# Node phase: projection, link and logit work reordered on the tensor and scalar engines, and the first bf16 part of xr produced by the scalar engine

A Trainium2 kernel in raw Bass, reviewed for correctness before it was run.

## The reference

~~~python
import numpy as np
import jax
import jax.numpy as jnp
def _softmax(x, axis=-1):
    return jax.nn.softmax(x, axis=axis)
def _gelu(x):
    return jax.nn.gelu(x, approximate=True)
def _silu(x):
    return jax.nn.silu(x)
def _sigmoid(x):
    return jax.nn.sigmoid(x)
def _layernorm(x, axis=-1, eps=1e-05):
    m = jnp.mean(x, axis=axis, keepdims=True)
    v = jnp.var(x, axis=axis, keepdims=True)
    return (x - m) / jnp.sqrt(v + eps)
def _scatter_add(tgt, idx, src, axis=0):
    return tgt.at[idx].add(src)
def _segment_sum(src, seg, n):
    return jax.ops.segment_sum(src, seg, n)
kernel_name = 'mk_gnn_ffn_d1_gnn_r16_8f972c'
def setup_inputs(seed: int=0):
    np.random.seed(seed)
    _w = jnp.asarray
    def _rec_inputs():
        import jax
        import jax.numpy as jnp
        _gk = jax.random.key(seed)
        x = -8.776e-05 + 1 * jax.random.normal(jax.random.fold_in(_gk, 1), (1250, 256), jnp.float32)
        src = jax.random.randint(jax.random.fold_in(_gk, 2), (40000,), 0, 1250, jnp.int32)
        dst = jnp.minimum((1250 * jax.random.uniform(jax.random.fold_in(_gk, 3), (40000,)) ** 2.0).astype(jnp.int32), 19999)
        _o = jnp.argsort(dst, stable=True)
        src = src[_o]
        dst = dst[_o]
        return (x, src, dst)
    x, src, dst = _rec_inputs()
    def _L0_gnn_setup():
        import jax, jax.numpy as jnp
        import numpy as np
        N, E, IN_DIM, HEADS, HEAD_DIM = (1250, 20000, 256, 4, 64)
        OUT_DIM = HEADS * HEAD_DIM
        NEG_SLOPE = 0.2
        LN_EPS = 1e-05
        SM_EPS = 1e-16
        def _gatv2_block(x, edge_index, W_l, W_r, att, bias, gamma, beta):
            src, dst = (edge_index[0], edge_index[1])
            xl = (x @ W_l).reshape(N, HEADS, HEAD_DIM)
            xr = (x @ W_r).reshape(N, HEADS, HEAD_DIM)
            e = xl[src] + xr[dst]
            e = jnp.where(e >= 0, e, NEG_SLOPE * e)
            score = jnp.einsum('ehd,hd->eh', e, att)
            m = jax.ops.segment_max(score, dst, num_segments=N)
            m = jnp.where(jnp.isfinite(m), m, 0.0)
            ex = jnp.exp(score - m[dst])
            denom = jax.ops.segment_sum(ex, dst, num_segments=N)
            alpha = ex / (denom[dst] + SM_EPS)
            agg = jax.ops.segment_sum(alpha[:, :, None] * xl[src], dst, num_segments=N)
            out = agg.reshape(N, OUT_DIM) + bias
            h = jax.nn.elu(out) + x
            mu = jnp.mean(h, axis=-1, keepdims=True)
            var = jnp.mean(jnp.square(h - mu), axis=-1, keepdims=True)
            return (h - mu) * jax.lax.rsqrt(var + LN_EPS) * gamma + beta
        key = jax.random.key(seed)
        ks = jax.random.split(key, 9)
        s = 1.0 / np.sqrt(IN_DIM)
        return {'x': jax.random.normal(ks[0], (N, IN_DIM), jnp.float32), 'edge_index': jax.random.randint(ks[1], (2, E), 0, N, jnp.int32), 'W_l': jax.random.normal(ks[2], (IN_DIM, OUT_DIM), jnp.float32) * s, 'W_r': jax.random.normal(ks[3], (IN_DIM, OUT_DIM), jnp.float32) * s, 'att': jax.random.normal(ks[4], (HEADS, HEAD_DIM), jnp.float32) * s, 'bias': jnp.zeros((OUT_DIM,), jnp.float32), 'gamma': jnp.ones((OUT_DIM,), jnp.float32), 'beta': jnp.zeros((OUT_DIM,), jnp.float32)}
    _L0_gnn_all = _L0_gnn_setup()
    _L0_gnn_in = {k: v for k, v in _L0_gnn_all.items() if k in ('W_l', 'W_r', 'att', 'bias', 'gamma', 'beta')}
    del _L0_gnn_all
    def _L0_ffn_setup():
        import jax, jax.numpy as jnp
        import numpy as np
        D_IN, D_HID, D_OUT = (256, 512, 256)
        N_EXPERTS, TOP_K = (64, 2)
        B, S = (8, 256)
        key = jax.random.key(seed)
        ks = jax.random.split(key, 8)
        scale_in = 1.0 / np.sqrt(D_IN)
        scale_hid = 1.0 / np.sqrt(D_HID)
        return {'x': jax.random.normal(ks[0], (B, S, D_IN), dtype=jnp.float32), 'Wr': jax.random.uniform(ks[1], (D_IN, N_EXPERTS), jnp.float32, -scale_in, scale_in), 'br': jax.random.uniform(ks[2], (N_EXPERTS,), jnp.float32, -scale_in, scale_in), 'W1': jax.random.uniform(ks[3], (N_EXPERTS, D_IN, D_HID), jnp.float32, -scale_in, scale_in), 'b1': jax.random.uniform(ks[4], (N_EXPERTS, D_HID), jnp.float32, -scale_in, scale_in), 'W2': jax.random.uniform(ks[5], (N_EXPERTS, D_HID, D_OUT), jnp.float32, -scale_hid, scale_hid), 'b2': jax.random.uniform(ks[6], (N_EXPERTS, D_OUT), jnp.float32, -scale_hid, scale_hid)}
    _L0_ffn_all = _L0_ffn_setup()
    _L0_ffn_in = {k: v for k, v in _L0_ffn_all.items() if k in ('Wr', 'br', 'W1', 'b1', 'W2', 'b2')}
    del _L0_ffn_all
    return {'x': x, 'src': src, 'dst': dst, 'L0_gnn_W_l': _L0_gnn_in['W_l'], 'L0_gnn_W_r': _L0_gnn_in['W_r'], 'L0_gnn_att': _L0_gnn_in['att'], 'L0_gnn_bias': _L0_gnn_in['bias'], 'L0_gnn_gamma': _L0_gnn_in['gamma'], 'L0_gnn_beta': _L0_gnn_in['beta'], 'L0_ffn_Wr': _L0_ffn_in['Wr'], 'L0_ffn_br': _L0_ffn_in['br'], 'L0_ffn_W1': _L0_ffn_in['W1'], 'L0_ffn_b1': _L0_ffn_in['b1'], 'L0_ffn_W2': _L0_ffn_in['W2'], 'L0_ffn_b2': _L0_ffn_in['b2']}
def reference(x, src, dst, L0_gnn_W_l, L0_gnn_W_r, L0_gnn_att, L0_gnn_bias, L0_gnn_gamma, L0_gnn_beta, L0_ffn_Wr, L0_ffn_br, L0_ffn_W1, L0_ffn_b1, L0_ffn_W2, L0_ffn_b2):
    import jax
    import jax.numpy as jnp
    def _L0_gnn_ref(x, edge_index, W_l, W_r, att, bias, gamma, beta):
        import jax, jax.numpy as jnp
        import numpy as np
        N, E, IN_DIM, HEADS, HEAD_DIM = (1250, 20000, 256, 4, 64)
        OUT_DIM = HEADS * HEAD_DIM
        NEG_SLOPE = 0.2
        LN_EPS = 1e-05
        SM_EPS = 1e-16
        def _gatv2_block(x, edge_index, W_l, W_r, att, bias, gamma, beta):
            src, dst = (edge_index[0], edge_index[1])
            xl = (x @ W_l).reshape(N, HEADS, HEAD_DIM)
            xr = (x @ W_r).reshape(N, HEADS, HEAD_DIM)
            e = xl[src] + xr[dst]
            e = jnp.where(e >= 0, e, NEG_SLOPE * e)
            score = jnp.einsum('ehd,hd->eh', e, att)
            m = jax.ops.segment_max(score, dst, num_segments=N)
            m = jnp.where(jnp.isfinite(m), m, 0.0)
            ex = jnp.exp(score - m[dst])
            denom = jax.ops.segment_sum(ex, dst, num_segments=N)
            alpha = ex / (denom[dst] + SM_EPS)
            agg = jax.ops.segment_sum(alpha[:, :, None] * xl[src], dst, num_segments=N)
            out = agg.reshape(N, OUT_DIM) + bias
            h = jax.nn.elu(out) + x
            mu = jnp.mean(h, axis=-1, keepdims=True)
            var = jnp.mean(jnp.square(h - mu), axis=-1, keepdims=True)
            return (h - mu) * jax.lax.rsqrt(var + LN_EPS) * gamma + beta
        return _gatv2_block(x, edge_index, W_l, W_r, att, bias, gamma, beta)
    def _L0_ffn_ref(x, Wr, br, W1, b1, W2, b2):
        import jax, jax.numpy as jnp
        import numpy as np
        D_IN, D_HID, D_OUT = (256, 512, 256)
        N_EXPERTS, TOP_K = (64, 2)
        B, S = (8, 256)
        Bx, Sx, D = x.shape
        xf = x.reshape(-1, D)
        T = xf.shape[0]
        E = Wr.shape[1]
        logits = xf @ Wr + br
        topk_logits, topk_idx = jax.lax.top_k(logits, TOP_K)
        gates = jax.nn.softmax(topk_logits, axis=1)
        combine = jnp.zeros((T, E), xf.dtype).at[jnp.arange(T)[:, None], topk_idx].add(gates)
        out = jnp.zeros((T, W2.shape[-1]), xf.dtype)
        for e in range(E):
            h = jax.nn.relu(xf @ W1[e] + b1[e])
            y = h @ W2[e] + b2[e]
            out = out + combine[:, e:e + 1] * y
        return out.reshape(Bx, Sx, -1)
    edge_index = jnp.stack([src, dst])
    x = x + _L0_gnn_ref(_layernorm(x, axis=-1), edge_index, L0_gnn_W_l, L0_gnn_W_r, L0_gnn_att, L0_gnn_bias, L0_gnn_gamma, L0_gnn_beta)
    x = x + _L0_ffn_ref(_layernorm(x, axis=-1)[None], L0_ffn_Wr, L0_ffn_br, L0_ffn_W1, L0_ffn_b1, L0_ffn_W2, L0_ffn_b2)[0]
    return x
_drawn_inputs = setup_inputs
def setup_inputs(seed=0):
    import zlib
    import numpy as np
    out = dict(_drawn_inputs(seed))
    spreads = {'L0_gnn_bias': (0.0, 0.1), 'L0_gnn_gamma': (1.0, 0.2), 'L0_gnn_beta': (0.0, 0.1)}
    factors = {'L0_gnn_W_r': 3.145, 'L0_ffn_b1': 8.0, 'L0_ffn_b2': 6.185}
    for name, (base, spread) in spreads.items():
        noise = np.random.default_rng([zlib.crc32(name.encode()), seed]).standard_normal(out[name].shape)
        drawn = base * np.exp(spread * noise) if base else spread * noise
        out[name] = jnp.asarray(drawn.astype(out[name].dtype))
    for name, factor in factors.items():
        out[name] = (out[name] * factor).astype(out[name].dtype)
    return out
~~~

## The kernel before

This version passed the check below.

Parts that the change does not touch are left out, as marked.

~~~python
from contextlib import ExitStack
import numpy as np
import concourse.bass as bass
from concourse import mybir
ALU = mybir.AluOpType
ACT = mybir.ActivationFunctionType
AX_X = mybir.AxisListType.X
F32 = mybir.dt.float32
BF16 = mybir.dt.bfloat16
I32 = mybir.dt.int32
P = 128
N, D = 1250, 256
DX = D + 4
E = 40000
HEADS, HD = 4, 64
NW = -(-N // P)
NREM = N - (NW - 1) * P
NPAD = NW * P
TILES = -(-E // P)
U = 5
CH = 3
NI = -(-(TILES + NW - 1) // (2 * U * CH)) * 2 * U * CH
CI = NI // CH
STEPS = NI // U
ROWS = TILES + 1
EPAD = ROWS * P - E
BIG = 1e30
WPAD = 8
SLOPE = 0.2
LN_EPS = 1e-5
SM_EPS = 1e-16
NE, HID, TOPK = 64, 512, 2
KC, HC = D // P, HID // P
CAP = 96
RING = 16
GR, AHEAD = 3, 1
EARLY = 7
XR, YR = RING // 2, RING // 4
AR = 3
OVB = (N * TOPK) // CAP
SLOTS = (NE + OVB) * CAP
class Chain:
    def __init__(self, eng, sem):
        self.eng, self.sem, self.n = eng, sem, 0
    def __call__(self, ins):
        ins.then_inc(self.sem, 1)
        self.n += 1
        return self.n
    def then(self, ins):
        self(ins)
        self.eng.wait_ge(self.sem, self.n)
def col(ap, *sizes):
    shape = list(ap.shape)
    for s in sizes:
        ap = ap.unsqueeze(len(shape))
        shape.append(s)
    return ap.broadcast_to(shape)
def load_weights(eng, W1, W2, w1, w2, w_in, q, e):
    eng.dma_start(w1[q][:, :, :], W1[bass.ds(e, 1), :, :].rearrange("e (p c) n -> (e p) c n", c=KC)).then_inc(w_in[q], 16)
# ... lines 60 to 66 left out
def load_windows(pe, regs, wrow, s):
    pe.load(regs, wrow[0:1, bass.ds(s, 1), 0:U].rearrange("o s u -> o (s u)"))
    return [pe.snap(x, min_val=0, max_val=NW - 1) for x in regs]
def gnn_moe(nc, x, src, dst, Wl, Wr, att, bias, gamma, beta, Rw, Rb, W1, b1, W2, b2, out):
    with ExitStack() as ctx:
        def sb(name, shape, dt=F32):
            return ctx.enter_context(nc.sbuf_tensor(name, shape, dt))
        def dram(name, shape, dt=F32):
            return nc.dram_tensor(name, shape, dt, kind="Internal").ap()
        def sem(name):
            return ctx.enter_context(nc.semaphore(name))
        srcp = dram("srcp", [ROWS, P], I32)
        dstp = dram("dstp", [ROWS, P], I32)
        xl_tab = dram("xl_tab", [NPAD, DX])
        gathered_d = dram("gathered_d", [STEPS, P, U * D])
        rel_d = dram("rel_d", [NI + 2 * U, P], BF16)
        xs_d = dram("xs_d", [SLOTS, D])
        ys_d = dram("ys_d", [SLOTS, D])
        ident = sb("ident", [P, P])
        prow = sb("prow", [P, 1])
        iota32 = sb("iota32", [P, P])
# ... lines 88 to 95 left out
        def esb(name, shape, dt=F32):
            return edges.enter_context(nc.sbuf_tensor(name, shape, dt, side="right"))
        REL = esb("REL", [P, NI])
        wrow = esb("wrow", [1, STEPS, WPAD], I32)
        A = esb("A", [P, NI, HEADS])
        R = [esb(f"R{b}", [P, U * D]) for b in range(AR)]
        with ExitStack() as graph:
            def gsb(name, shape, dt=F32):
                return graph.enter_context(nc.sbuf_tensor(name, shape, dt))
            iotai = gsb("iotai", [P, NI], I32)
            xr3 = gsb("xr3", [P, NW * 3 * DX], BF16)
            attb = gsb("attb", [P, D])
            S = gsb("S", [P, NI + U, HEADS])
            srcI = gsb("srcI", [P, NI + 3 * U], I32)
            valid = gsb("valid", [CI, CH, P])
            gd = gsb("gd", [CI, CH, P])
            pen = gsb("pen", [CI, CH * HEADS * P + 1])
            go_on = gsb("go_on", [CI, CH * HEADS * P + 1])
            masked = gsb("masked", [CI, CH, P])
            ends = gsb("ends", [CI, 2, CH, P])
# ... lines 116 to 118 left out
            G = [gsb(f"G{g}", [P, U, DX]) for g in range(GR)]
# ... lines 120 to 123 left out
        for q in range(RING):
            w1.append(ctx.enter_context(nc.sbuf_tensor(f"w1_{q}", [P, KC, HID], F32)))
            w2.append(ctx.enter_context(nc.sbuf_tensor(f"w2_{q}", [P, HC, D], F32)))
        with nc.psum_tensor("agg", [P, NW * D], F32) as agg:
# ... lines 128 to 139 left out
def node_phase(nc, v):
    (x, src, dst, Wl, Wr, att, bias, gamma, beta, srcp, dstp, xl_tab, rel_d, ident, prow, iota32, iotai,
     xs, xn, xr3, attb, bg, S, REL, srcI, wrow, valid, gd) = (v[k] for k in (
         "x src dst Wl Wr att bias gamma beta srcp dstp xl_tab rel_d ident prow iota32 iotai "
         "xs xn xr3 attb bg S REL srcI wrow valid gd").split())
    pen, go_on, masked, ends, ends_pen, through, through_pen, G, gathered = (
        v[k] for k in "pen go_on masked ends ends_pen through through_pen G gathered".split())
    with ExitStack() as ctx:
        def sb(name, shape, dt=F32):
            return ctx.enter_context(nc.sbuf_tensor(name, shape, dt))
        def sem(name):
            return ctx.enter_context(nc.semaphore(name))
        Wlr = sb("Wlr", [P, KC, 2 * D])
        pad = sb("pad", [1, 2, EPAD], I32)
        lastd = sb("lastd", [P, CH], I32)
# ... lines 155 to 170 left out
        rstd = sb("rstd", [P, NW])
        xnT = sb("xnT", [P, KC, NPAD])
        xlr = sb("xlr", [P, NW, 2, DX])
        Watt = sb("Watt", [P, KC, 2 * HEADS])
        watp = sb("watp", [P, KC, 2 * D])
        rem = sb("rem", [P, 2, DX])
        cut = sb("cut", [CI, CH, P])
        pen1 = sb("pen1", [CI, CH, P])
        go_on1 = sb("go_on1", [CI, CH, P])
        link = sb("link", [HEADS, NI + 1])
        solid = sb("solid", [HEADS, NI])
# ... lines 182 to 184 left out
        dstT = sb("dstT", [CI, CH, P], I32)
        srcF = sb("srcF", [CI, CH, P])
        dstF = sb("dstF", [CI, CH, P])
        clampd = sb("clampd", [CI, CH, P])
        relm = sb("relm", [CI, CH, P])
        rel16 = sb("rel16", [CI, CH, P], BF16)
        psT = ctx.enter_context(nc.psum_tensor("psT", [P, 2, 512], F32))
        psX = ctx.enter_context(nc.psum_tensor("psX", [P, 2, 512], F32))
        psI = ctx.enter_context(nc.psum_tensor("psI", [P, 512], F32))
        psJ = ctx.enter_context(nc.psum_tensor("psJ", [P, 512], F32))
        psE = ctx.enter_context(nc.psum_tensor("psE", [P, 2, 512], F32))
        x_in, w_in, c_in, pad_set, tables, last_in, items_in, xl_out = map(sem, (
            "x_in", "w_in", "c_in", "pad_set", "tables", "last_in", "items_in", "xl_out"))
        consts, dv, rooted, normed, xT_ps, xT_sb, proj, xlr_sb, before_set, t_ps, t_set, rel_set, rel_ps = map(
            sem, ("consts", "dv_node", "rooted", "normed", "xT_ps", "xT_sb", "proj", "xlr_sb",
                  "before_set", "t_ps", "t_set", "rel_set", "rel_ps"))
        gd_set, srcI_set, ends_ps, linked, link_ps, cut_set, by_head, lin_sb = map(
            sem, ("gd_set", "srcI_set", "ends_ps", "linked", "link_ps", "cut_set", "by_head", "lin_sb"))
        iotas, zeroed = sem("iotas"), sem("zeroed")
        rel16_set, rel_out = sem("rel16_set"), sem("rel_out")
        var_set, proj_lin, watt_set = sem("var_set"), sem("proj_lin"), sem("watt_set")
        block = ctx.enter_context(nc.Block())
        @block.sync
        def _(sp):
            sp.wait_ge(zeroed, 1)
            sp.dma_start(xs[:, 0:NW - 1, :], x[0:(NW - 1) * P, :].rearrange("(w p) f -> p w f", p=P)).then_inc(x_in, 16)
            sp.dma_start(xs[0:NREM, NW - 1, :], x[(NW - 1) * P:N, :]).then_inc(x_in, 16)
            sp.dma_start(Wlr[:, :, 0:D], Wl.rearrange("(c p) n -> p c n", p=P)).then_inc(w_in, 16)
            sp.dma_start(Wlr[:, :, D:2 * D], Wr.rearrange("(c p) n -> p c n", p=P)).then_inc(w_in, 16)
            sp.wait_ge(rel16_set, 1)
            sp.dma_start(rel_d[0:NI, :].rearrange("(c k) e -> k c e", c=CH), rel16[:, :, :]).then_inc(rel_out, 16)
            sp.dma_start(rel_d[NI:NI + 2 * U, :], rel16[0:2 * U, 0, :]).then_inc(rel_out, 16)
            sp.wait_ge(lin_sb, 1)
            sp.wait_ge(xlr_sb, NW // 2)
            sp.dma_start(xl_tab.rearrange("(w p) f -> p w f", p=P), xlr[:, :, 0, :]).then_inc(xl_out, 16)
            sp.wait_ge(rel_out, 32)
        @block.scalar
        def _(act):
            for i, (tab, a) in enumerate(((srcp, src), (dstp, dst))):
                flat = tab.rearrange("t e -> (t e)")
                act.dma_start(flat[0:E].rearrange("(a b) -> a b", a=16), a.rearrange("(a b) -> a b", a=16)).then_inc(tables, 16)
                act.wait_ge(pad_set, 2)
                act.dma_start(flat[E:E + EPAD].rearrange("(a b) -> a b", a=1), pad[0:1, i, :]).then_inc(tables, 16)
            act.wait_ge(tables, 64)
            act.wait_ge(zeroed, 2)
            for c in range(CH):
                n = min(P, TILES - c * P)
                act.dma_start(lastd[0:n, c:c + 1], dstp[c * P:c * P + n, P - 1:P],
                              allow_slow_non_contiguous=True).then_inc(last_in, 16)
            act.dma_start(attb[:, :], att.rearrange("h d -> (h d)").unsqueeze(0).broadcast_to([P, D])).then_inc(c_in, 16)
            for i, a in enumerate((bias, gamma, beta)):
                act.dma_start(bg[:, i, :], a.unsqueeze(0).broadcast_to([P, D])).then_inc(c_in, 16)
            act.wait_ge(var_set, 1)
            nc.scalar.activation(std[:, :], rstd[:, :], ACT.Sqrt).then_inc(rooted, 1)
            for i in range(NW // 2):
                act.wait_ge(xT_ps, i + 1)
                nc.scalar.copy(xnT[:, :, 2 * i * P:(2 * i + 2) * P].rearrange("p c (w q) -> p w c q", q=P),
                               psT[:, i % 2, :].rearrange("p (w c q) -> p w c q", w=2, c=KC)).then_inc(xT_sb, 1)
            act.wait_ge(proj_lin, 1)
            nc.scalar.copy(xlr[:, :, :, D:DX], psT[:, 0, 0:2 * HEADS * NW].rearrange("p (w j h) -> p w j h", w=NW, j=2)
                           ).then_inc(lin_sb, 1)
            for j in range(2):
                for i in range(NW // 2):
                    n = j * (NW // 2) + i
                    act.wait_ge(proj, n + 1)
                    nc.scalar.copy(xlr[:, 2 * i:2 * i + 2, j, 0:D], psX[:, n % 2, :].rearrange("p (w f) -> p w f", w=2)
                                   ).then_inc(xlr_sb, 1)
            for n, (one, each) in enumerate(((pen1, pen), (go_on1, go_on))):
                act.wait_ge(cut_set, n + 1)
                nc.scalar.copy(each[:, 0:CH * HEADS * P].rearrange("p (c h e) -> p c h e", c=CH, h=HEADS),
                               one[:, :, :].unsqueeze(2).broadcast_to([CI, CH, HEADS, P])).then_inc(by_head, 1)
            act.wait_ge(by_head, 2)
            act.wait_ge(c_in, 64)
        @block.gpsimd
        def _(g):
            nc.gpsimd.memset(ident[:, :], 0.0).then_inc(consts, 1)
            nc.gpsimd.memset(pad[:, 0, :], 0).then_inc(pad_set, 1)
            nc.gpsimd.memset(pad[:, 1, :], NPAD - 1).then_inc(pad_set, 1)
            g.wait_ge(consts, 1)
            nc.gpsimd.affine_select(out=ident[:, :], in_=ident[:, :], compare_op=ALU.not_equal, fill=1.0, base=0,
                                    pattern=[[-1, P]], channel_multiplier=1).then_inc(consts, 1)
            nc.gpsimd.iota(iotai[:, :], pattern=[[1, NI]], base=0, channel_multiplier=0).then_inc(iotas, 1)
            nc.gpsimd.iota(kcol_i[:, :], pattern=[[CI, CH]], base=0, channel_multiplier=1).then_inc(iotas, 1)
            nc.gpsimd.iota(pcol_i[:, :], pattern=[[P, CH]], base=0, channel_multiplier=1).then_inc(iotas, 1)
            g.wait_ge(t_set, 1)
            g.wait_ge(tables, 64)
# ... lines 271 to 280 left out
        def _(pe):
            pe.wait_ge(consts, 2)
            pe.wait_ge(before_set, 1)
            for c in range(CH):
                nc.tensor.matmul(psI[0:1, 0:NI], ones[:, :], before[:, c, :], start=(c == 0), stop=(c == CH - 1))
            for m in range(CH):
                for c in range(CH):
                    last = nc.tensor.matmul(psJ[0:CI, m:m + 1], before[:, c, m * CI:(m + 1) * CI], ones[:, :],
                                            start=(c == 0), stop=(c == CH - 1))
            last.then_inc(t_ps, 1)
            pe.wait_ge(normed, NW)
            for i in range(NW // 2):
                if i >= 2:
                    pe.wait_ge(xT_sb, i - 1)
                for w in range(2):
                    for c in range(KC):
                        q = (w * KC + c) * P
                        last = nc.tensor.transpose(psT[:, i % 2, q:q + P], xn[:, 2 * i + w, c * P:(c + 1) * P], ident[:, :])
                last.then_inc(xT_ps, 1)
            pe.wait_ge(xT_sb, NW // 2)
            pe.wait_ge(w_in, 32)
            pe.wait_ge(watt_set, 1)
            for w in range(NW):
                for c in range(KC):
                    last = nc.tensor.matmul(psT[:, 0, w * 2 * HEADS:(w + 1) * 2 * HEADS], xnT[:, c, w * P:(w + 1) * P],
                                            Watt[:, c, :], start=(c == 0), stop=(c == KC - 1))
            last.then_inc(proj_lin, 1)
            for j in range(2):
                for i in range(NW // 2):
                    n = j * (NW // 2) + i
                    if n >= 2:
                        pe.wait_ge(xlr_sb, n - 1)
                    for w in range(2 * i, 2 * i + 2):
                        for c in range(KC):
                            last = nc.tensor.matmul(psX[:, n % 2, (w % 2) * D:(w % 2 + 1) * D], xnT[:, c, w * P:(w + 1) * P],
                                                    Wlr[:, c, j * D:(j + 1) * D], start=(c == 0), stop=(c == KC - 1))
                    last.then_inc(proj, 1)
                if j == 0:
                    for k, a in enumerate((srcF, relm)):
                        pe.wait_ge(rel_set, k + 1)
                        for c in range(CH):
                            last = nc.tensor.transpose(psE[:, k, c * CI:(c + 1) * CI], a[:, c, :], ident[0:CI, 0:CI])
                        last.then_inc(rel_ps, 1)
                    pe.wait_ge(gd_set, 1)
                    for k, e in ((0, 0), (1, P - 1)):
                        for c in range(CH):
                            last = nc.tensor.transpose(psI[0:HEADS, c * CI:(c + 1) * CI] if k == 0 else psJ[0:HEADS, c * CI:(c + 1) * CI],
                                                       gd[:, c, e:e + 1].broadcast_to([CI, HEADS]), ident[0:CI, 0:CI])
                    last.then_inc(ends_ps, 1)
            pe.wait_ge(linked, 1)
            for j in range(2):
                for c in range(CH):
                    q = (j * CH + c) * HEADS
                    last = nc.tensor.transpose(psI[0:CI, q:q + HEADS], link[:, c * CI + j:(c + 1) * CI + j],
                                               ident[0:HEADS, 0:HEADS])
            last.then_inc(link_ps, 1)
        @block.vector
        def _(dve):
            c = Chain(dve, dv)
            nc.vector.memset(xs[:, :, :], 0.0).then_inc(zeroed, 1)
            nc.vector.memset(lastd[:, :], 1 << 20).then_inc(zeroed, 1)
            c(nc.vector.memset(ones[:, :], 1.0))
            c(nc.vector.memset(S[:, :, :], 0.0))
            dve.wait_ge(consts, 2)
            dve.wait_ge(iotas, 3)
            c(nc.vector.tensor_copy(prow[:, :], pcol_i[:, 0:1]))
            c(nc.vector.tensor_copy(iota32[:, :], iotai[:, 0:P]))
            c(nc.vector.tensor_copy(iotak[:, :], iotai[:, :]))
            c(nc.vector.tensor_copy(kcol[:, :], kcol_i[:, :]))
            c(nc.vector.tensor_copy(pcol[:, :], pcol_i[:, :]))
            dve.wait_ge(last_in, 48)
            c.then(nc.vector.tensor_scalar(lastd[:, :], lastd[:, :], 7, None, ALU.logical_shift_right))
# ... lines 353 to 371 left out
            dve.wait_ge(t_ps, 1)
            c.then(nc.vector.tensor_tensor(wrf[:, :], iotak[0:1, :], psI[0:1, 0:NI], ALU.subtract))
            c.then(nc.vector.tensor_scalar(wrow[:, :, 0:U], wrf[:, :].rearrange("o (s u) -> o s u", u=U), float(NW - 1), None, ALU.min))
            c.then(nc.vector.tensor_tensor(wcol[:, :], kcol[:, :], psJ[0:CI, 0:CH], ALU.subtract))
            c.then(nc.vector.tensor_scalar(wcol[:, :], wcol[:, :], float(NW - 1), float(P), ALU.min, ALU.mult))
            nc.vector.tensor_scalar(tcol_i[:, :], psJ[0:CI, 0:CH], float(ROWS - 1), None, ALU.min).then_inc(t_set, 1)
            dve.wait_ge(c_in, 64)
            dve.wait_ge(w_in, 32)
            c.then(nc.vector.tensor_tensor(watp[:, :, :].rearrange("p c (j f) -> p (c j) f", j=2),
                                           Wlr[:, :, :].rearrange("p c (j f) -> p (c j) f", j=2),
                                           attb[:, :].unsqueeze(1).broadcast_to([P, 2 * KC, D]), ALU.mult))
            c.then(nc.vector.tensor_reduce(Watt[:, :, :], watp[:, :, :].rearrange("p c (h d) -> p c h d", d=HD), AX_X, ALU.add))
            nc.vector.tensor_scalar(Watt[:, :, :], Watt[:, :, :], SLOPE, None, ALU.mult).then_inc(watt_set, 1)
            c.then(nc.vector.tensor_scalar(attb[:, :], attb[:, :], 1.0 - SLOPE, None, ALU.mult))
            dve.wait_ge(items_in, 16 * 2 * CH)
            nc.vector.tensor_copy(srcF[:, :, :], srcT[:, :, :]).then_inc(rel_set, 1)
            c.then(nc.vector.tensor_copy(dstF[:, :, :], dstT[:, :, :]))
            for j in range(CH):
# ... lines 390 to 392 left out
            c.then(nc.vector.tensor_tensor(valid[:, :, :], clampd[:, :, :], dstF[:, :, :], ALU.is_equal))
            c.then(nc.vector.scalar_tensor_tensor(out=relm[:, :, :], in0=dstF[:, :, :], scalar=1.0, in1=valid[:, :, :],
                                                  op0=ALU.add, op1=ALU.mult))
            nc.vector.tensor_scalar(relm[:, :, :], relm[:, :, :], -1.0, None, ALU.add).then_inc(rel_set, 1)
            dve.wait_ge(rel_set, 2)
            nc.vector.tensor_copy(rel16[:, :, :], relm[:, :, :]).then_inc(rel16_set, 1)
            for j in range(CH):
                last = nc.vector.tensor_scalar(gd[:, j, :], clampd[:, j, :], wcol[:, j:j + 1], None, ALU.add)
                c(last) if j < CH - 1 else last.then_inc(gd_set, 1)
            dve.wait_ge(rel_ps, 1)
            nc.vector.tensor_copy(srcI[:, 0:NI], psE[:, 0, 0:NI]).then_inc(srcI_set, 1)
            c(nc.vector.memset(srcI[:, NI:NI + 3 * U], 0))
            dve.wait_ge(rel_ps, 2)
            c(nc.vector.tensor_copy(REL[:, 0:NI], psE[:, 1, 0:NI]))
            dve.wait_ge(gd_set, 1)
            V = nc.vector
            c(V.memset(cut[:, :, :], 1.0))
            c(V.memset(link[:, :], 0.0))
            c(V.memset(pen[:, CH * HEADS * P:CH * HEADS * P + 1], -BIG))
            c(V.memset(go_on[:, CH * HEADS * P:CH * HEADS * P + 1], 0.0))
            c(V.tensor_scalar(masked[:, :, :], valid[:, :, :], -1.0, 3 * BIG, ALU.add, ALU.mult))
            dve.wait_ge(ends_ps, 1)
            c(V.tensor_copy(ends_gd[:, 0, :], psI[0:HEADS, 0:NI]))
            c(V.tensor_copy(ends_gd[:, 1, :], psJ[0:HEADS, 0:NI]))
            dve.wait_ge(dv, c.n)
            c(V.tensor_tensor(cut[:, :, 1:P], gd[:, :, 1:P], gd[:, :, 0:P - 1], ALU.not_equal))
            V.tensor_tensor(link[:, 1:NI], ends_gd[:, 0, 1:NI], ends_gd[:, 1, 0:NI - 1], ALU.is_equal).then_inc(linked, 1)
            c(V.tensor_tensor(solid[:, :], ends_gd[:, 0, :], ends_gd[:, 1, :], ALU.is_equal))
            dve.wait_ge(dv, c.n)
            dve.wait_ge(linked, 1)
            V.tensor_scalar(pen1[:, :, :], cut[:, :, :], -BIG, None, ALU.mult).then_inc(cut_set, 1)
            V.tensor_scalar(go_on1[:, :, :], cut[:, :, :], 0.0, None, ALU.is_equal).then_inc(cut_set, 1)
            c(V.tensor_tensor(through[:, 0, :], link[:, 0:NI], solid[:, :], ALU.mult))
            c(V.tensor_tensor(through[:, 1, :], link[:, 1:NI + 1], solid[:, :], ALU.mult))
            dve.wait_ge(link_ps, 1)
            c(V.tensor_copy(linkc[:, :, :], psI[0:CI, 0:2 * CH * HEADS].rearrange(
                "p (j c h) -> p j c h", j=2, c=CH)[:, :, :, 0]))
            dve.wait_ge(dv, c.n)
            c(V.tensor_scalar(through_pen[:, :, :], through[:, :, :], -1.0, BIG, ALU.add, ALU.mult))
            for j, e in ((0, 0), (1, P - 1)):
                for k in range(CH):
                    c(V.tensor_scalar(ends[:, j, k, :], gd[:, k, :], gd[:, k, e:e + 1], linkc[:, j, k:k + 1],
                                      ALU.is_equal, ALU.mult))
            dve.wait_ge(dv, c.n)
            c.then(V.tensor_scalar(ends_pen[:, :, :, :], ends[:, :, :, :], -1.0, BIG, ALU.add, ALU.mult))
            for i in range(NW // 2):
                xr = xlr[:, 2 * i:2 * i + 2, 1, :]
                part = [xr3[:, 6 * i * DX:6 * (i + 1) * DX].rearrange("p (w j f) -> p w j f", w=2, j=3)[:, :, j, :] for j in range(3)]
                dve.wait_ge(xlr_sb, NW // 2 + i + 1)
                c.then(V.tensor_copy(part[0], xr))
                c.then(V.tensor_tensor(rem[:, :, :], xr, part[0], ALU.subtract))
                c.then(V.tensor_copy(part[1], rem[:, :, :]))
                c(V.tensor_tensor(part[2], rem[:, :, :], part[1], ALU.subtract))
            dve.wait_ge(dv, c.n)
def score_phase(nc, v):
    xs_d, ys_d, G, gathered = (v[k] for k in "xs_d ys_d G gathered".split())
    xl_tab, gathered_d, rel_d, prow, xr3, attb, S, srcI, wrow = (
        v[k] for k in "xl_tab gathered_d rel_d prow xr3 attb S srcI wrow".split())
    BODY = 6
    assert STEPS % BODY == 0
    with ExitStack() as ctx:
        def sb(name, shape, dt=F32):
            return ctx.enter_context(nc.sbuf_tensor(name, shape, dt))
        def sem(name):
            return ctx.enter_context(nc.semaphore(name))
# ... lines 458 to 462 left out
        MT = sb("MT", [P, 2, U * P], BF16)
        psE = [ctx.enter_context(nc.psum_tensor(f"psE{b}", [P, 3 * 512], F32)) for b in range(2)]
# ... lines 465 to 502 left out
        def _(sp):
            def load_rel(b, s):
                sp.dma_start(relb[b][:, :], rel_d[bass.ds(s * U, U), :].rearrange("(o u) e -> o (u e)", o=1)
                             .broadcast_to([P, U * P])).then_inc(rel_in[b], 16)
            def clear(of, lo, n):
                sp.dma_start(of.rearrange("(b s) f -> s b f", s=CAP)[:, bass.ds(lo, n), :],
                             zslot[:, :].unsqueeze(1).broadcast_to([CAP, n, D])).then_inc(zout, 16)
            def step(s, b, r, n):
                sp.wait_ge(onehot, s + 1)
# ... lines 512 to 529 left out
        def _(pe):
            pe.sem_inc(expanded, 2)
            regs = [pe.alloc_register(f"window{u}") for u in range(U)]
            def expand(s, b, r, n):
# ... lines 534 to 536 left out
                for u in range(U):
                    w = ws[u]
                    for j in range(3):
                        last = nc.tensor.matmul(psE[b][:, u * D:(u + 1) * D], MT[:, b, u * P:(u + 1) * P],
                                                xr3[:, bass.ds(w * (3 * DX) + j * DX, D)],
                                                start=(j == 0), stop=(j == 2))
                    q = U * D + u * HEADS
                    for j in range(3):
                        last = nc.tensor.matmul(psE[b][:, q:q + HEADS], MT[:, b, u * P:(u + 1) * P],
                                                xr3[:, bass.ds(w * (3 * DX) + j * DX + D, HEADS)],
                                                start=(j == 0), stop=(j == 2))
                last.then_inc(expanded, 1)
            steps(pe, expand)
        @block.scalar
        def _(act):
            act.sem_inc(leaked, 1)
            def copy_idx(r, s):
                nc.scalar.copy(idx[:, r, :], srcI[:, bass.ds(s * U, U)]).then_inc(idx_set, 1)
            def leak(s, b, r, n):
                act.wait_ge(summed, s + GR + 1)
# ... lines 557 to 561 left out
        def _(dve):
# ... lines 563 to 568 left out
            def weight(b, s):
                dve.wait_ge(leaked, s + 1)
                nc.vector.tensor_tensor(leaky[:, b, :].rearrange("p (u f) -> p u f", u=U),
                                        leaky[:, b, :].rearrange("p (u f) -> p u f", u=U),
                                        attb[:, :].unsqueeze(1).broadcast_to([P, U, D]), ALU.mult).then_inc(weighted, 1)
            def dot(b, s):
                dve.wait_ge(weighted, s + 1)
                nc.vector.tensor_reduce(S[:, bass.ds(s * U, U), :], leaky[:, b, :].rearrange("p (u h d) -> p u h d", u=U, h=HEADS),
                                        AX_X, ALU.add).then_inc(scored, 1)
            def step(i, j):
# ... lines 579 to 584 left out
                nc.vector.tensor_tensor(esum[:, b, :].rearrange("p (u f) -> p u f", u=U),
                                        psE[b][:, 0:U * D].rearrange("p (u f) -> p u f", u=U), G[r][:, :, 0:D], ALU.add)
                nc.vector.tensor_tensor(lin[:, bass.ds(s * U, U), :], psE[b][:, U * D:U * DX].rearrange("p (u h) -> p u h", u=U),
                                        G[r][:, :, D:DX], ALU.add).then_inc(summed, 1)
                dot(1 - b, s)
            build_onehot(0, 16)
# ... lines 591 to 599 left out
def softmax_phase(nc, v):
    ident, S, A, gathered_d, R, loaded = (v[k] for k in "ident S A gathered_d R loaded".split())
    pen, go_on, masked, ends, ends_pen, through, through_pen = (
        v[k] for k in "pen go_on masked ends ends_pen through through_pen".split())
    with ExitStack() as ctx:
        def sb(name, shape, dt=F32):
            return ctx.enter_context(nc.sbuf_tensor(name, shape, dt))
        def sem(name):
            return ctx.enter_context(nc.semaphore(name))
        full = [CI, CH, HEADS, P]
        T = sb("T", full)
# ... lines 611 to 615 left out
        psS = [ctx.enter_context(nc.psum_tensor(f"psS{c}", [P, 512], F32)) for c in range(CH)]
        psR = [ctx.enter_context(nc.psum_tensor(f"psR{j}", [P, 512], F32)) for j in range(2)]
        psC = ctx.enter_context(nc.psum_tensor("psC", [P, 512], F32))
# ... lines 619 to 631 left out
        def _(pe):
            for c in range(CH):
                for h in range(HEADS):
                    last = nc.tensor.transpose(psS[c][0:CI, h * P:(h + 1) * P], S[:, U + c * CI:U + (c + 1) * CI, h], ident[:, :])
                last.then_inc(scores_ps, 1)
            for r in range(2):
                for j, (scan, e) in enumerate(((fwd, P - 1), (bwd, 0))):
                    for c in range(CH):
                        pe.wait_ge(scanned[j], r * CH + c + 1)
                        last = nc.tensor.transpose(psR[j][0:HEADS, c * CI:(c + 1) * CI], scan[:, c, :, e], ident[0:CI, 0:CI])
                    last.then_inc(rows_ps[j], 1)
                for j in range(2):
# ... lines 644 to 665 left out
        def _(dve):
            c = Chain(dve, dv)
            V = nc.vector
            def by_head(mark):
                return mark.unsqueeze(1).broadcast_to([CI, HEADS, P])
            def chunk(a, k):
# ... lines 672 to 727 left out
def aggregate_phase(nc, v):
    (gathered_d, iota32, A, REL, wrow, bg, xs, xn, R, loaded, agg, W1, W2, w1, w2, w_in) = (
        v[k] for k in "gathered_d iota32 A REL wrow bg xs xn R loaded agg W1 W2 w1 w2 w_in".split())
    with ExitStack() as ctx:
        def sb(name, shape, dt=F32):
            return ctx.enter_context(nc.sbuf_tensor(name, shape, dt))
        def sem(name):
            return ctx.enter_context(nc.semaphore(name))
        msg = [sb(f"msg{b}", [P, U * D]) for b in range(AR)]
        M = [sb(f"M32_{b}", [P, U * P]) for b in range(AR)]
# ... lines 738 to 794 left out
        def _(dve):
            V = nc.vector
# ... lines 797 to 812 left out
def route_phase(nc, v):
# ... lines 814 to 816 left out
    GROUPS = (range(0, 6), range(6, NW))
    B1W = 512 // NE
    MORE = -(-N // CAP) - 1
    PARTS = ((0, 0, 2), (0, 2, 5), (0, 5, B1W), (1, B1W, NW))
    with ExitStack() as ctx:
        def sb(name, shape, dt=F32):
            return ctx.enter_context(nc.sbuf_tensor(name, shape, dt))
        def sem(name):
            return ctx.enter_context(nc.semaphore(name))
# ... lines 826 to 859 left out
        psT = ctx.enter_context(nc.psum_tensor("psTr", [P, 2, 512], F32))
# ... lines 861 to 873 left out
        def _(sp):
            sp.dma_start(Rws[:, :, :], Rw.rearrange("(c p) n -> p c n", p=P)).then_inc(rw_in, 16)
            sp.dma_start(Rbb[:, :], Rb.unsqueeze(0).broadcast_to([P, NE])).then_inc(rw_in, 16)
            sp.dma_start(b1T[:, :, :], b1.rearrange("e (p m) -> p e m", m=HC)).then_inc(rw_in, 16)
            for q in range(EARLY, RING):
# ... lines 879 to 881 left out
        def _(act):
# ... lines 883 to 893 left out
            for w in range(NW):
                act.wait_ge(hT_ps, w + 1)
                nc.scalar.copy(hT[:, w, :], psT[:, w % 2, 0:KC * P]).then_inc(hT_sb, 1)
            act.wait_ge(shifted, 1)
            nc.scalar.activation(gates[:, :, 1], diff[:, :], ACT.Exp).then_inc(expd, 1)
        @block.gpsimd
        def _(g):
            G = nc.gpsimd
# ... lines 902 to 920 left out
        def _(pe):
# ... lines 922 to 950 left out
            pe.wait_ge(ov_set, 1)
            nc.tensor.transpose(psO[0:1, :], ovc[:, :], ident[:, :]).then_inc(ov_ps, 1)
        @block.vector
        def _(dve):
            V = nc.vector
            c = Chain(dve, dv)
            for i in range(NW // 2):
                V.tensor_tensor(z[:, 2 * i:2 * i + 2, :], agg[:, 2 * i * D:(2 * i + 2) * D].rearrange("p (w f) -> p w f", w=2),
                                bg[:, 0, :].unsqueeze(1).broadcast_to([P, 2, D]), ALU.add).then_inc(z_set, 1)
            def variances(r, of, ws):
                for w in ws:
# ... lines 962 to 1057 left out
def expert_phase(nc, v):
    (ident, W1, W2, b2, xs_d, ys_d, b1T) = (v[k] for k in "ident W1 W2 b2 xs_d ys_d b1T".split())
    w1, w2, w_in = (v[k] for k in "w1 w2 w_in".split())
    with ExitStack() as ctx:
        def sb(name, shape, dt=F32):
            return ctx.enter_context(nc.sbuf_tensor(name, shape, dt))
        def sem(name):
            return ctx.enter_context(nc.semaphore(name))
        b2e = [sb(f"b2e_{r}", [CAP, D]) for r in range(XR)]
        X = [sb(f"X{r}", [CAP, D]) for r in range(XR)]
        xT = sb("xT", [P, 2, KC * CAP])
        hid = sb("hid", [P, 2, HC * CAP])
        Y = [sb(f"Y{r}", [CAP, D]) for r in range(YR)]
        psX = ctx.enter_context(nc.psum_tensor("psXe", [P, 2, 512], F32))
        psH = ctx.enter_context(nc.psum_tensor("psH", [P, 2, 512], F32))
        psY = ctx.enter_context(nc.psum_tensor("psY", [P, 2, 512], F32))
# ... lines 1074 to 1083 left out
        def load_tokens(sp, r, e):
            sp.dma_start(b2e[r][:, :], b2[bass.ds(e, 1), :].broadcast_to([CAP, D])).then_inc(x_in[r], 16)
            sp.dma_start(X[r][:, :], xs_d[bass.ds(e * CAP, CAP), :]).then_inc(x_in[r], 16)
        @block.sync
# ... lines 1088 to 1104 left out
        LASTG = NE // RING - 1
# ... lines 1106 to 1176 left out
        def _(act):
            act.sem_inc(xT_set, 2)
            def copy_x(grp, r):
                e, b = grp * RING + r, r % 2
                act.wait_ge(turned, e + 1)
                nc.scalar.copy(xT[:, b, :], psX[:, b, 0:KC * CAP]).then_inc(xT_set, 1)
            def step(grp, r, left):
                e, b = grp * RING + r, r % 2
# ... lines 1185 to 1193 left out
def overflow_phase(nc, v):
    (ident, W1, W2, b2, xs_d, ys_d, b1T, nov, ovx) = (v[k] for k in "ident W1 W2 b2 xs_d ys_d b1T nov ovx".split())
    with ExitStack() as ctx:
        def sb(name, shape, dt=F32):
            return ctx.enter_context(nc.sbuf_tensor(name, shape, dt))
        def sem(name):
            return ctx.enter_context(nc.semaphore(name))
# ... lines 1201 to 1203 left out
        X = sb("oX", [CAP, D])
        xT = sb("oxT", [P, KC * CAP])
        hid = sb("ohid", [P, HC * CAP])
        Y = sb("oY", [CAP, D])
        psX = ctx.enter_context(nc.psum_tensor("opsX", [P, 512], F32))
        psH = ctx.enter_context(nc.psum_tensor("opsH", [P, 512], F32))
        psY = ctx.enter_context(nc.psum_tensor("opsY", [P, 512], F32))
# ... lines 1211 to 1214 left out
        def _(sp):
            n = sp.value_load(nov[0:1, 0:1], min_val=0, max_val=OVB)
            with sp.If(n > 0):
                sp.sem_inc(went, 16)
                with sp.Fori(0, OVB) as k:
# ... lines 1220 to 1222 left out
                    sp.dma_start(w2[:, :, :], W2[bass.ds(e, 1), :, :].rearrange("e (p m) n -> (e p) m n", m=HC)).then_inc(came, 16)
                    sp.dma_start(b2e[:, :], b2[bass.ds(e, 1), :].broadcast_to([CAP, D])).then_inc(came, 16)
                    sp.dma_start(X[:, :], xs_d[bass.ds((k + NE) * CAP, CAP), :]).then_inc(came, 16)
                    sp.wait_ge(y_set, k + 1)
# ... lines 1227 to 1249 left out
        def _(dve):
            n = dve.value_load(nov[0:1, 0:1], min_val=0, max_val=OVB)
            with dve.If(n > 0):
                with dve.Fori(0, OVB) as k:
                    e = dve.value_load(ovx[0:1, bass.ds(k, 1)], min_val=0, max_val=NE - 1)
                    dve.wait_ge(turned, k + 1)
                    nc.vector.tensor_copy(xT[:, :], psX[:, 0:KC * CAP]).then_inc(xT_set, 1)
                    dve.wait_ge(hid_ps, k + 1)
                    nc.vector.tensor_tensor(hid[:, :].rearrange("p (m t) -> p m t", m=HC),
# ... lines 1259 to 1265 left out
def combine_phase(nc, v):
    out, xs, ys_d, slot, gates, fetched = (v[k] for k in "out xs ys_d slot gates fetched".split())
    with ExitStack() as ctx:
        def sem(name):
            return ctx.enter_context(nc.semaphore(name))
        yg = ctx.enter_context(nc.sbuf_tensor("yg", [P, NW, TOPK, D], F32))
# ... lines 1272 to 1298 left out
_INS = ["x", "src", "dst", "L0_gnn_W_l", "L0_gnn_W_r", "L0_gnn_att", "L0_gnn_bias", "L0_gnn_gamma", "L0_gnn_beta",
        "L0_ffn_Wr", "L0_ffn_br", "L0_ffn_W1", "L0_ffn_b1", "L0_ffn_W2", "L0_ffn_b2"]
def kernel(**inputs):
# ... lines 1302 to 1305 left out
    for name in _INS:
        a = np.ascontiguousarray(inputs[name])
        arrays[f"in_{name}"] = a
        args.append(nc.dram_tensor(f"in_{name}", a.shape, mybir.dt.from_np(a.dtype), kind="ExternalInput").ap())
    args.append(nc.dram_tensor("out_x", (N, D), F32, kind="ExternalOutput").ap())
# ... lines 1311 to 1314 left out
~~~

## The change

The change shortens the node phase's critical path. The tensor engine interleaves the item and run-end transposes with the left projections, and does the small attention-logit matmuls and link transposes before the right projections, so the vector engine's mask work starts earlier. The scalar engine takes over the first bf16 term of the three-term split of `xr`, signalled by a new semaphore `xr_hi`. The vector engine then only computes the remainders.

~~~diff
--- before.py
+++ after.py
@@ -197,14 +197,17 @@
             "x_in", "w_in", "c_in", "pad_set", "tables", "last_in", "items_in", "xl_out"))
         consts, dv, rooted, normed, xT_ps, xT_sb, proj, xlr_sb, before_set, t_ps, t_set, rel_set, rel_ps = map(
             sem, ("consts", "dv_node", "rooted", "normed", "xT_ps", "xT_sb", "proj", "xlr_sb",
                   "before_set", "t_ps", "t_set", "rel_set", "rel_ps"))
+        xr_hi = sem("xr_hi")
         gd_set, srcI_set, ends_ps, linked, link_ps, cut_set, by_head, lin_sb = map(
             sem, ("gd_set", "srcI_set", "ends_ps", "linked", "link_ps", "cut_set", "by_head", "lin_sb"))
         iotas, zeroed = sem("iotas"), sem("zeroed")
         rel16_set, rel_out = sem("rel16_set"), sem("rel_out")
         var_set, proj_lin, watt_set = sem("var_set"), sem("proj_lin"), sem("watt_set")
         block = ctx.enter_context(nc.Block())
+        def xr3_part(i, j):
+            return xr3[:, 6 * i * DX:6 * (i + 1) * DX].rearrange("p (w j f) -> p w j f", w=2, j=3)[:, :, j, :]
         @block.sync
         def _(sp):
             sp.wait_ge(zeroed, 1)
             sp.dma_start(xs[:, 0:NW - 1, :], x[0:(NW - 1) * P, :].rearrange("(w p) f -> p w f", p=P)).then_inc(x_in, 16)
@@ -239,21 +242,26 @@
             for i in range(NW // 2):
                 act.wait_ge(xT_ps, i + 1)
                 nc.scalar.copy(xnT[:, :, 2 * i * P:(2 * i + 2) * P].rearrange("p c (w q) -> p w c q", q=P),
                                psT[:, i % 2, :].rearrange("p (w c q) -> p w c q", w=2, c=KC)).then_inc(xT_sb, 1)
-            act.wait_ge(proj_lin, 1)
-            nc.scalar.copy(xlr[:, :, :, D:DX], psT[:, 0, 0:2 * HEADS * NW].rearrange("p (w j h) -> p w j h", w=NW, j=2)
-                           ).then_inc(lin_sb, 1)
             for j in range(2):
                 for i in range(NW // 2):
                     n = j * (NW // 2) + i
                     act.wait_ge(proj, n + 1)
                     nc.scalar.copy(xlr[:, 2 * i:2 * i + 2, j, 0:D], psX[:, n % 2, :].rearrange("p (w f) -> p w f", w=2)
                                    ).then_inc(xlr_sb, 1)
-            for n, (one, each) in enumerate(((pen1, pen), (go_on1, go_on))):
-                act.wait_ge(cut_set, n + 1)
-                nc.scalar.copy(each[:, 0:CH * HEADS * P].rearrange("p (c h e) -> p c h e", c=CH, h=HEADS),
-                               one[:, :, :].unsqueeze(2).broadcast_to([CI, CH, HEADS, P])).then_inc(by_head, 1)
+                    if j == 1:
+                        act.wait_ge(lin_sb, 1)
+                        act.wait_ge(xlr_sb, n + 1)
+                        nc.scalar.copy(xr3_part(i, 0), xlr[:, 2 * i:2 * i + 2, 1, :]).then_inc(xr_hi, 1)
+                if j == 0:
+                    act.wait_ge(proj_lin, 1)
+                    nc.scalar.copy(xlr[:, :, :, D:DX], psT[:, 0, 0:2 * HEADS * NW].rearrange("p (w j h) -> p w j h", w=NW, j=2)
+                                   ).then_inc(lin_sb, 1)
+                    for n, (one, each) in enumerate(((pen1, pen), (go_on1, go_on))):
+                        act.wait_ge(cut_set, n + 1)
+                        nc.scalar.copy(each[:, 0:CH * HEADS * P].rearrange("p (c h e) -> p c h e", c=CH, h=HEADS),
+                                       one[:, :, :].unsqueeze(2).broadcast_to([CI, CH, HEADS, P])).then_inc(by_head, 1)
             act.wait_ge(by_head, 2)
             act.wait_ge(c_in, 64)
         @block.gpsimd
         def _(g):
@@ -299,42 +307,46 @@
                 last.then_inc(xT_ps, 1)
             pe.wait_ge(xT_sb, NW // 2)
             pe.wait_ge(w_in, 32)
             pe.wait_ge(watt_set, 1)
+            def project(j, i):
+                n = j * (NW // 2) + i
+                if n >= 2:
+                    pe.wait_ge(xlr_sb, n - 1)
+                for w in range(2 * i, 2 * i + 2):
+                    for c in range(KC):
+                        last = nc.tensor.matmul(psX[:, n % 2, (w % 2) * D:(w % 2 + 1) * D], xnT[:, c, w * P:(w + 1) * P],
+                                                Wlr[:, c, j * D:(j + 1) * D], start=(c == 0), stop=(c == KC - 1))
+                last.then_inc(proj, 1)
+            for i in range(3):
+                project(0, i)
+            for k, a in enumerate((srcF, relm)):
+                pe.wait_ge(rel_set, k + 1)
+                for c in range(CH):
+                    last = nc.tensor.transpose(psE[:, k, c * CI:(c + 1) * CI], a[:, c, :], ident[0:CI, 0:CI])
+                last.then_inc(rel_ps, 1)
+            pe.wait_ge(gd_set, 1)
+            for ps, e in ((psI, 0), (psJ, P - 1)):
+                for c in range(CH):
+                    last = nc.tensor.transpose(ps[0:HEADS, c * CI:(c + 1) * CI], gd[:, c, e:e + 1].broadcast_to([CI, HEADS]),
+                                               ident[0:CI, 0:CI])
+            last.then_inc(ends_ps, 1)
+            for i in range(3, NW // 2):
+                project(0, i)
             for w in range(NW):
                 for c in range(KC):
                     last = nc.tensor.matmul(psT[:, 0, w * 2 * HEADS:(w + 1) * 2 * HEADS], xnT[:, c, w * P:(w + 1) * P],
                                             Watt[:, c, :], start=(c == 0), stop=(c == KC - 1))
             last.then_inc(proj_lin, 1)
-            for j in range(2):
-                for i in range(NW // 2):
-                    n = j * (NW // 2) + i
-                    if n >= 2:
-                        pe.wait_ge(xlr_sb, n - 1)
-                    for w in range(2 * i, 2 * i + 2):
-                        for c in range(KC):
-                            last = nc.tensor.matmul(psX[:, n % 2, (w % 2) * D:(w % 2 + 1) * D], xnT[:, c, w * P:(w + 1) * P],
-                                                    Wlr[:, c, j * D:(j + 1) * D], start=(c == 0), stop=(c == KC - 1))
-                    last.then_inc(proj, 1)
-                if j == 0:
-                    for k, a in enumerate((srcF, relm)):
-                        pe.wait_ge(rel_set, k + 1)
-                        for c in range(CH):
-                            last = nc.tensor.transpose(psE[:, k, c * CI:(c + 1) * CI], a[:, c, :], ident[0:CI, 0:CI])
-                        last.then_inc(rel_ps, 1)
-                    pe.wait_ge(gd_set, 1)
-                    for k, e in ((0, 0), (1, P - 1)):
-                        for c in range(CH):
-                            last = nc.tensor.transpose(psI[0:HEADS, c * CI:(c + 1) * CI] if k == 0 else psJ[0:HEADS, c * CI:(c + 1) * CI],
-                                                       gd[:, c, e:e + 1].broadcast_to([CI, HEADS]), ident[0:CI, 0:CI])
-                    last.then_inc(ends_ps, 1)
             pe.wait_ge(linked, 1)
             for j in range(2):
                 for c in range(CH):
                     q = (j * CH + c) * HEADS
                     last = nc.tensor.transpose(psI[0:CI, q:q + HEADS], link[:, c * CI + j:(c + 1) * CI + j],
                                                ident[0:HEADS, 0:HEADS])
             last.then_inc(link_ps, 1)
+            for i in range(NW // 2):
+                project(1, i)
         @block.vector
         def _(dve):
             c = Chain(dve, dv)
             nc.vector.memset(xs[:, :, :], 0.0).then_inc(zeroed, 1)
@@ -436,11 +448,10 @@
             dve.wait_ge(dv, c.n)
             c.then(V.tensor_scalar(ends_pen[:, :, :, :], ends[:, :, :, :], -1.0, BIG, ALU.add, ALU.mult))
             for i in range(NW // 2):
                 xr = xlr[:, 2 * i:2 * i + 2, 1, :]
-                part = [xr3[:, 6 * i * DX:6 * (i + 1) * DX].rearrange("p (w j f) -> p w j f", w=2, j=3)[:, :, j, :] for j in range(3)]
-                dve.wait_ge(xlr_sb, NW // 2 + i + 1)
-                c.then(V.tensor_copy(part[0], xr))
+                part = [xr3_part(i, j) for j in range(3)]
+                dve.wait_ge(xr_hi, i + 1)
                 c.then(V.tensor_tensor(rem[:, :, :], xr, part[0], ALU.subtract))
                 c.then(V.tensor_copy(part[1], rem[:, :, :]))
                 c(V.tensor_tensor(part[2], rem[:, :, :], part[1], ALU.subtract))
             dve.wait_ge(dv, c.n)
~~~

## The check

The check is the build for the chip, then a run in the instruction-level simulator with its race detector on. The run must end, and the outputs must be finite and agree with the reference within bounds. The ways it can end:

A. it passes
B. a data race: two accesses to the same memory (SBUF, PSUM or DRAM) that nothing orders, a PSUM bank conflict among them
C. a semaphore race: a wait that different increments can meet, or an increment or clear that is not ordered with a wait and can change what the wait sees
D. deadlock or hang: instructions wait on each other for ever, whether the build finds the cycle, the simulator stops, or the run times out
E. NaN or inf turns up in an output or on the way
F. wrong values: finite, but they differ from the reference by more than the check allows
G. a read of memory that was never written or still holds another tile's data, or an access out of bounds
H. the build refuses the kernel: no space, an operand or instruction that the hardware rules do not allow, or a check of the builder such as low-precision accumulation
I. the chip stops the program with an error

## The review, before the run

Constants: NW = 10, so each side has 5 projection pairs. NI = 330 and CI = 110.

**Progress.**
- PE runs `project(0, 0..2)`, needing at most `xlr_sb` 1. It then waits for `rel_set` 2 and `gd_set` 1.
- DVE reaches `gd_set` without needing any later PE or ACT result. `t_ps`, `c_in`, `items_in` and `watt_set` do not depend on the projections.
- `project(0,3)` and `project(0,4)` need `xlr_sb` 2 and 3, which ACT gives after `proj` 2 and 3.
- ACT then waits for `proj_lin` and `cut_set`. The `cut_set` work needs `ends_ps`, which is issued before `project(0,3)`.
- `link_ps` now comes before `project(1,0)`, so DVE passes its link wait earlier. No cycle was found.

**Counts.** `proj` and `xlr_sb` each reach 10, and `xr_hi` reaches 5 against a last wait of 5. `by_head` reaches 2. Each has one incrementing engine, so no wait can be met by a foreign increment.

**PSUM.**
- `psX` has two banks. Pair n waits for `xlr_sb` n-1, so the copy of pair n-2 from that bank is done.
- `psT[:, 0]` is reused for the logits only after `pe.wait_ge(xT_sb, NW // 2)`.
- The link transposes rewrite `psI` only after `linked`, which follows DVE's completed reads of it.
- Accumulation groups in a bank stay sequential, so one start flag does not damage an open group.

**xlr and xl_tab.** SP still waits for `lin_sb` 1 and `xlr_sb` 5, which are exactly the left copies plus the logits. The later right-side writes touch other bytes.

**xr3 part 0.** ACT waits for `lin_sb` and for its own `xlr_sb` n+1 before it reads all DX columns. DVE reads the part after `xr_hi` i+1. Shapes match as [128, 2, 260], and slices for different i and j are disjoint. The remainder is taken against the bf16 value actually stored, so its rounding is corrected by the other terms.

**rem, the least trusted place.** It is one buffer, `[P, 2, DX]`, reused on all five trips. Before the change, trip i ended with
`c(V.tensor_tensor(part[2], rem[:, :, :], part[1], ALU.subtract))`, which increments `dv` and does not wait.

The next trip began with `c.then(V.tensor_copy(part[0], xr))`. That waited for the whole `dv` count, the previous part 2 included, before `rem` was written again. So the removed copy also ordered the reuse of `rem`.

After the change the sequence is:
- trip 0: write `rem` (wait 1), write part 1 (wait 2), issue part 2 reading `rem` (count 3, no wait);
- trip 1: `dve.wait_ge(xr_hi, 2)`, then write `rem`.

Counting `dv` from the start of the loop, only 2 is known at that write, while the reader is number 3. `xr_hi` 2 comes from ACT, whose second copy depends on `proj`, `lin_sb` and `xlr_sb`, none of which follows DVE's part 2. The same gap occurs on four trip boundaries.

This is a write after a read on one engine. In-order streaming probably keeps the values right on silicon. The Trainium skill's "VectorE: DVE Perf Modes" reports a missing semaphore as unsafe for read-after-write, and does not measure this direction. The kernel puts waits on its same-engine hazards, and no visible line relies on bare program order for a reuse like this. A detector that needs completion before the conflicting access will report `rem`. One that trusts engine order for reads will not.

**Other.** One more semaphore and no new SBUF or PSUM. `xr3_part` is defined before the engine functions that call it. The final DVE wait on `dv` and its `xr_hi` 5 cover all of `xr3` before the score phase.

A repair is to make the part 2 line `c.then`, or to alternate two `rem` buffers.

Chances: A 40%, B 52%, C 1%, D 2%, E 0.5%, F 1.5%, G 1%, H 1.5%, I 0.5%.

Forecast: B.

## The result

The version failed with a data race.

~~~text
RaceCondition: Single-core race (core 0)
WRITE(rem) without proper synchronization with prior op READ(rem) which is DVE instruction #98, but this WRITE is only synchronized with DVE instructions through #97.
Prior Instruction I-461 : DVE TensorTensor wait:S[dv_node]>=74 out=[dt.bfloat16@xr3_set+520:[[7800, 128], [780, 2], [1, 260]]] in=[dt.float32@rem_set:[[520, 128], [1, 520]], dt.bfloat16@xr3_set+260:[[7800, 128], [780, 2], [1, 260]]] op=AluOpType.subtract  update:S[dv_node]++1
Current Instruction I-463 : DVE TensorTensor wait:S[xr_hi]>=2 out=[dt.float32@rem_set:[[520, 128], [1, 520]]] in=[dt.float32@xlr_set+1300:[[5200, 128], [520, 2], [1, 260]], dt.bfloat16@xr3_set+1560:[[7800, 128], [780, 2], [1, 260]]] op=AluOpType.subtract  update:S[dv_node]++1
~~~

## The repair

A later version passed the same check. Against the failing version:

~~~diff
--- before.py
+++ after.py
@@ -167,19 +167,19 @@
         tcol_i = sb("tcol_i", [CI, CH], I32)
         stats = sb("stats", [P, NW, 6])
         mv = sb("mv", [P, NW, 2])
         std = sb("std", [P, NW])
         rstd = sb("rstd", [P, NW])
         xnT = sb("xnT", [P, KC, NPAD])
         xlr = sb("xlr", [P, NW, 2, DX])
         Watt = sb("Watt", [P, KC, 2 * HEADS])
         watp = sb("watp", [P, KC, 2 * D])
-        rem = sb("rem", [P, 2, DX])
+        rem = sb("rem", [P, NW, DX])
         cut = sb("cut", [CI, CH, P])
         pen1 = sb("pen1", [CI, CH, P])
         go_on1 = sb("go_on1", [CI, CH, P])
         link = sb("link", [HEADS, NI + 1])
         solid = sb("solid", [HEADS, NI])
         ends_gd = sb("ends_gd", [HEADS, 2, NI])
         linkc = sb("linkc", [CI, 2, CH])
         srcT = sb("srcT", [CI, CH, P], I32)
         dstT = sb("dstT", [CI, CH, P], I32)
@@ -445,21 +445,21 @@
                 for k in range(CH):
                     c(V.tensor_scalar(ends[:, j, k, :], gd[:, k, :], gd[:, k, e:e + 1], linkc[:, j, k:k + 1],
                                       ALU.is_equal, ALU.mult))
             dve.wait_ge(dv, c.n)
             c.then(V.tensor_scalar(ends_pen[:, :, :, :], ends[:, :, :, :], -1.0, BIG, ALU.add, ALU.mult))
             for i in range(NW // 2):
                 xr = xlr[:, 2 * i:2 * i + 2, 1, :]
                 part = [xr3_part(i, j) for j in range(3)]
                 dve.wait_ge(xr_hi, i + 1)
-                c.then(V.tensor_tensor(rem[:, :, :], xr, part[0], ALU.subtract))
-                c.then(V.tensor_copy(part[1], rem[:, :, :]))
-                c(V.tensor_tensor(part[2], rem[:, :, :], part[1], ALU.subtract))
+                c.then(V.tensor_tensor(rem[:, 2 * i:2 * i + 2, :], xr, part[0], ALU.subtract))
+                c.then(V.tensor_copy(part[1], rem[:, 2 * i:2 * i + 2, :]))
+                c(V.tensor_tensor(part[2], rem[:, 2 * i:2 * i + 2, :], part[1], ALU.subtract))
             dve.wait_ge(dv, c.n)
 def score_phase(nc, v):
     xs_d, ys_d, G, gathered = (v[k] for k in "xs_d ys_d G gathered".split())
     xl_tab, gathered_d, rel_d, prow, xr3, attb, S, srcI, wrow = (
         v[k] for k in "xl_tab gathered_d rel_d prow xr3 attb S srcI wrow".split())
     BODY = 6
     assert STEPS % BODY == 0
     with ExitStack() as ctx:
         def sb(name, shape, dt=F32):
~~~

## Which parts matter

Each of these was run through the same check:

- only the part of the repair at lines 176 to 176 (from `rem = sb("rem", [P, 2, DX])`) of the failing version: was refused by the build ("AssertionError: tensor_tensor free size mismatch: AP[0] has 2600 elements per partition, AP[1] has 520 elements per partition /   line 1322, in kernel: gnn_moe(nc, *args) /   line 121, in gnn_moe: node_phase(nc, locals())")
- only the part of the repair at lines 454 to 456 (from `c.then(V.tensor_tensor(rem[:, :, :], xr, part[0], ALU.subtract))`) of the failing version: was refused by the build ("IndexError: slice (Some(2), Some(4), None) for dimension 1 is out of range [0, 2] for [128, 2, 260] /   line 1322, in kernel: gnn_moe(nc, *args) /   line 121, in gnn_moe: node_phase(nc, locals())")

## Why

**The fault.** `rem` is one buffer, declared `rem = sb("rem", [P, 2, DX])`, and the vector engine uses it on every trip of the loop over `NW // 2` = 5 pairs. Each trip writes it once and reads it twice. The last reader is

`c(V.tensor_tensor(part[2], rem[:, :, :], part[1], ALU.subtract))`

`c(...)` increments `dv` but does not wait. `c.then(...)` also waits for the chain's whole count.

In the passing version the next trip began with `c.then(V.tensor_copy(part[0], xr))`. Its wait ran to the chain's current count, which includes the previous trip's part 2. Only then was `rem` written again. The change moved that copy to the scalar engine and put `dve.wait_ge(xr_hi, i + 1)` in its place. The vector engine's own wait went away with the copy.

**How the message comes about.** The addresses identify the trips, with DX = 260.
- I-461 writes `xr3_set+520`, which is 2 × 260. That is `part[2]` of trip 0.
- I-463 reads `xlr_set+1300` and `xr3_set+1560`. The first is 2 × 520 + 260, and the second is 6 × 260. These are `xr` and `part[0]` of trip 1, so I-463 is that trip's write of `rem`.

I-461 carries `wait:S[dv_node]>=74`, the wait that follows the part 1 copy, and raises `dv_node` to 75 itself. I-463 waits only for `S[xr_hi]>=2`. That value comes from the scalar engine's second copy. The lines shown for that copy wait on `proj`, `lin_sb` and `xlr_sb`, and none of these follows part 2 of trip 0.

So the vector engine has seen its own work complete through #97. The reader is #98, as the tool says. By the same code, the gap recurs at the other three trip boundaries, but the tool reports only the first.

**The repair.** It has two parts: `rem` becomes `[P, NW, DX]`, and the three lines in the loop use `rem[:, 2 * i:2 * i + 2, :]`. Each trip now has its own two windows, so no trip writes bytes that an earlier trip reads.

This cures the fault, because the conflict itself is gone. Within a trip the two `c.then` waits still order write, copy and subtract. The final `dve.wait_ge(dv, c.n)` still closes the loop. The cost is 2600 fp32 per partition instead of 520, or 8320 bytes more.

Neither part stands alone. Widening alone was refused with "tensor_tensor free size mismatch" (2600 against 520). Slicing alone was refused because the slice from 2 to 4 is out of range for a dimension of 2. These refusals concern shapes and say nothing about ordering.

Every other line of the change stays in the repaired version, which passed. The new order on the tensor and scalar engines is therefore not a fault by itself.

**Not settled.** Making the part 2 line `c.then` should also order the reuse without extra memory, at the price of one wait per trip (not run). Two alternating `rem` buffers should serve as well: the write on trip 2 follows trip 1's `c.then` waits, which cover part 2 of trip 0 (not run). No run shows whether any output value was actually damaged.

## On a chip

Nothing shown settles whether the chip would be harmed. The Trainium skill's "VectorE: DVE Perf Modes" reports stale data when a same-engine read follows a write without a semaphore, and this fault is the opposite order, a write after a read. Two `tensor_tensor` instructions streaming in order probably keep the values right, but no measurement shown covers it.

## The review in hindsight

The forecast was right, and so was the named place. The deciding step was to ask what the removed line had done besides copying: "So the removed copy also ordered the reuse of `rem`." The review then counted write 1, copy 2, reader 3, with 2 known at the next write. The tool shows the same step with a wait for 74 and a reader that makes 75.

It left 40% for a pass because it could not tell whether the detector trusts one engine's program order for an earlier read. The result answers that: it does not. The two repairs it offered, `c.then` on part 2 or two alternating buffers, differ from the one that passed and were not run.

## What to carry to other kernels

When an instruction moves to another engine, list what its wait ordered on the old engine, including later reuse of buffers that it never touched. A semaphore from the new producer orders that producer's work, and does not cover the old engine's own earlier reads unless the producer waited for them. For a scratch buffer reused in a loop, check that every reader of one trip is covered by a wait or an explicit drain before the first writer of the next, even when both are compute instructions of the same engine, because this race detector asks for it.
